# A change to a kernel

A Trainium2 kernel in raw Bass. Each change is traced through the code before it is run; then its result is given, and at the end why.

## The inputs

The reference program's inputs, by name, type and shape:

~~~text
x: float32 [64, 128, 256]
adj: int32 [64, 128, 128]
L0_gnn_ln1_g: float32 [256]
L0_gnn_ln1_b: float32 [256]
L0_gnn_ln2_g: float32 [256]
L0_gnn_ln2_b: float32 [256]
L0_gnn_wq: float32 [256, 256]
L0_gnn_bq: float32 [256]
L0_gnn_wk: float32 [256, 256]
L0_gnn_bk: float32 [256]
L0_gnn_wv: float32 [256, 256]
L0_gnn_bv: float32 [256]
L0_gnn_wo: float32 [256, 256]
L0_gnn_bo: float32 [256]
L0_gnn_w1: float32 [256, 1024]
L0_gnn_b1: float32 [1024]
L0_gnn_w2: float32 [1024, 256]
L0_gnn_b2: float32 [256]
L1_gnn_Wq: float32 [256, 256]
L1_gnn_Wk: float32 [256, 256]
L1_gnn_Wv: float32 [256, 256]
L1_gnn_Wo: float32 [256, 256]
L1_gnn_bo: float32 [256]
L1_gnn_gamma: float32 [256]
L1_gnn_beta: float32 [256]
~~~

## The kernel

This version passes the check below. Parts that the changes do not touch are left out, as marked.

~~~python
import concourse.bass as bass
from concourse import mybir
from contextlib import ExitStack
GRAPHS, NODES, D = 64, 128, 256
HEADS = 8
HD = D // HEADS
HIDDEN = 4 * D
PER = 4
GROUPS = GRAPHS // PER
TOK = PER * NODES
KT = D // 128
HT = HIDDEN // 128
HPT = 128 // HD
EPS = 1e-5
SCALE0 = 1.0 / float(HD) ** 0.5
SCALE1 = 1.0 / float(D) ** 0.5
MASKED = -1.0e30
CONSTS = 4
SPLIT = {n: i + 1 for i, n in enumerate(("wk", "wq", "wv", "wo", "w2", "w1", "qk1", "vo1"))}
ALL = slice(None)
LN_STEPS = 14
def build(nc, x, adj, ln1_g, ln1_b, ln2_g, ln2_b, wq, bq, wk, bk, wv, bv, wo, bo, w1, b1, w2, b2,
          wq1, wk1, wv1, wo1, bo1, gamma, beta, out):
    f32, f32r, i32 = mybir.dt.float32, mybir.dt.float32r, mybir.dt.int32
    ALU, ACT, AX = mybir.AluOpType, mybir.ActivationFunctionType, mybir.AxisListType
# ... lines 26 to 28 left out
    with ExitStack() as ctx:
        def sb(name, shape, dt=f32):
            return ctx.enter_context(nc.sbuf_tensor(name, shape, dt))
        def sem(name):
            return ctx.enter_context(nc.semaphore(name))
        def parts(name, shape):
            return sb(name + "_hi", shape, f32r), sb(name + "_lo", shape, f32r)
# ... lines 36 to 44 left out
        ident = sb("ident", [128, 128])
# ... lines 46 to 54 left out
        nx = sb("nx", [128, PER, D])
        qT = parts("qT", [128, KT, TOK])
        k_diag = parts("k_diag", [128, KT, HPT, TOK])
        v_one = sb("v_one", [128, PER, HEADS, HD + 1])
        p_s = sb("p_s", [128, 2, HEADS, NODES])
        neg_max = sb("neg_max", [128, 2, HEADS])
        pT = sb("pT", [128, 2, HEADS, NODES])
        rsum = sb("rsum", [128, 2, HEADS])
        attn = sb("attn", [128, 2, D])
        bv_cols = attn[:, 0, :].rearrange("p (t n) -> p t n", t=KT)
        attnT = parts("attnT", [128, 2, KT, NODES])
        x1 = sb("x1", [128, PER, D])
        n2T = parts("n2T", [128, KT, TOK])
        h_f = sb("h_f", [128, 2, TOK])
        hT = parts("hT", [128, HT, TOK])
        x2 = sb("x2", [128, PER, D])
        p1 = sb("p1", [128, PER, NODES])
        neg_max1 = sb("neg_max1", [128, PER])
        sum1 = sb("sum1", [128, PER])
        rsum1 = sb("rsum1", [128, PER])
        y = sb("y", [128, PER, D])
        x2T = [part[:, 0:KT, :] for part in hT]
        nxT = [part[:, KT:2 * KT, :] for part in hT]
        x2T_f = p_s[:, 0, :, :].rearrange("p h n -> p (h n)").rearrange("p (t n) -> p t n", t=KT)
        tT = p_s[:, 1, :, :].rearrange("p h n -> p (h n)").rearrange("p (t n) -> p t n", t=KT)
        vo = pT[:, 0, :, :].rearrange("p h n -> p (h n)").rearrange("p (b d) -> p b d", b=PER)
        p1T = pT[:, 1, 0:PER, :]
        raw = {"wk": x1[:, 0:KT, :], "wq": x1[:, KT:2 * KT, :]}
        raw["wv"], raw["wo"] = (h_f[:, i, :].rearrange("p (t n) -> p t n", t=KT) for i in range(2))
        raw["w1"] = pT[:, :, :, :].rearrange("p a h n -> p (a h n)").rearrange("p (t n) -> p t n", t=KT)
        raw["w2"] = p_s[:, :, :, :].rearrange("p a h n -> p (a h n)").rearrange("p (t n) -> p t n", t=HT)
        raw["wq1"], raw["wk1"] = x2[:, 0:KT, :], x2[:, KT:2 * KT, :]
        raw["wv1"], raw["wo1"] = y[:, 0:KT, :], y[:, KT:2 * KT, :]
        l1_T = {"wq1": raw["wv"], "wk1": raw["wo"], "wv1": raw["wq1"]}
        lns = {n: dict(stats=sb(f"stats{n}", [128, PER, 6]), mv=sb(f"mv{n}", [128, PER, 2]),
                       ve=sb(f"ve{n}", [128, PER]), rstd=sb(f"rstd{n}", [128, PER]),
                       shift=sb(f"shift{n}", [128, PER])) for n in (1, 2, 3)}
        bank = [ctx.enter_context(nc.psum_tensor(f"bank{i}", [128, 512], f32)) for i in range(8)]
# ... lines 93 to 110 left out
        pe_x2T = sem("pe_x2T")
# ... lines 112 to 118 left out
        act_pT, act_attnT = sem("act_pT"), sem("act_attnT")
        act_n2T = sem("act_n2T")
        act_h = sem("act_h")
        act_x2T, act_t, act_vo = sem("act_x2T"), sem("act_t"), sem("act_vo")
# ... lines 123 to 126 left out
        dve_pT, dve_r, dve_attn = sem("dve_pT"), sem("dve_r"), sem("dve_attn")
        dve_x1 = sem("dve_x1")
        dve_attnT = sem("dve_attnT")
        dve_n2T = sem("dve_n2T")
        dve_h_hi, dve_h = sem("dve_h_hi"), sem("dve_h")
        dve_x2 = sem("dve_x2")
        dve_x2T_hi, dve_x2T = sem("dve_x2T_hi"), sem("dve_x2T")
# ... lines 134 to 136 left out
        dve_y = sem("dve_y")
# ... lines 138 to 155 left out
        def _(sp):
            def load_x(g):
                sp.wait_ge(ln_dve[1], LN_STEPS * g)
                sp.wait_ge(pool_xbo, g)
                sp.dma_start(xs[:, :, :], x_v[g]).then_inc(x_load, 16)
            def load_adj(g):
                sp.wait_ge(pool_bias, 4 * g)
                sp.dma_start(adj_i[:, :, :], adj_v[g]).then_inc(adj_load, 16)
            def load_weight(n, dst, src):
                sp.dma_start(dst, src.rearrange("(t p) n -> p t n", p=128)).then_inc(w_load[n], 16)
            def store(g):
                sp.wait_ge(pool_out, 2 * g + 2)
                sp.dma_start(out_v[g], y[:, :, :]).then_inc(out_store, 16)
# ... lines 169 to 186 left out
            for half, finished, count in ((0, pool_out, 2 * GROUPS), (1, dve_out, 2)):
                b = slice(2 * half, 2 * half + 2)
                sp.wait_ge(finished, count)
                sp.dma_start(out_v[GROUPS - 1][:, b], y[:, b, :]).then_inc(out_store, 16)
            sp.wait_ge(out_store, 16 * (GROUPS + 1))
        @block.tensor
        def _(pe):
            mm, tr = nc.tensor.matmul, nc.tensor.transpose
            def mm3(out, a, b, first=True, last=True):
                (a_hi, a_lo), (b_hi, b_lo) = a, b
                mm(out, a_hi, b_hi, start=first, stop=False)
                mm(out, a_hi, b_lo, start=False, stop=False)
                return mm(out, a_lo, b_hi, start=False, stop=last)
            def both(p, *index):
                return [part[index] for part in p]
            def shift_columns(dst, w, b, cols_out):
                for m in range(cols_out):
                    for t in range(KT):
                        last = mm(dst[:, m:m + 1], w[:, t, 128 * m:128 * m + 128], b[:, t:t + 1],
                                  start=(t == 0), stop=(t == KT - 1))
                return last
            def shifts_kq():
                pe.wait_ge(ln1_load, LN1_ALL)
                for i, n in enumerate(("wk", "wq")):
                    pe.wait_ge(w_load[n], 16)
                    last = shift_columns(bank[6][:, KT * i:KT * i + KT], raw[n], cols["ln1_b"], KT)
                last.then_inc(pe_shift, 1)
            def shift_v():
                pe.wait_ge(w_load["wv"], 16)
                shift_columns(bank[7][:, 0:KT], raw["wv"], cols["ln1_b"], KT).then_inc(pe_shift, 1)
            def shift_bo():
                pe.wait_ge(dve_shift, 6)
                pe.wait_ge(w_load["wo"], 16)
                for t in range(KT):
                    last = mm(bank[7][:, 0:D], bv_cols[:, t, :], raw["wo"][:, t, :], start=(t == 0), stop=(t == KT - 1))
                last.then_inc(pe_shift, 1)
            def shifts_up():
                pe.wait_ge(dve_shift, 3)
                pe.wait_ge(w_load["w1"], 16)
                pe.wait_ge(col_load, COLS_ALL)
                shift_columns(bank[6], raw["w1"], cols["ln2_b"], HT).then_inc(pe_shift, 1)
            def l1_transpose(i):
                pe.wait_ge(w_load["l1"], L1_ALL)
                pe.wait_ge(dve_shift, 8)
                if i == 2:
                    pe.wait_ge(dve_l1, 1)
                for c in range(KT):
                    for r in range(KT):
                        last = tr(bank[7 - i % 2][:, D * c + 128 * r:D * c + 128 * r + 128],
                                  raw[("wq1", "wk1", "wv1")[i]][:, r, 128 * c:128 * c + 128], ident[:, :])
                last.then_inc(pe_l1, 1)
            def l1_product(k):
                pe.wait_ge(dve_l1, 2 + k)
                n, rhs = (("wq1", l1_T["wk1"]), ("wv1", raw["wo1"]))[k]
                for m in range(KT):
                    for c in range(KT):
                        last = mm(bank[6 + k][:, D * m:D * m + D], l1_T[n][:, c, 128 * m:128 * m + 128],
                                  rhs[:, c, :], start=(c == 0), stop=(c == KT - 1))
                last.then_inc(pe_l1_mm, 1)
            def weights(step):
                if step == 1:
                    l1_transpose(0)
                    l1_transpose(1)
                if step == 2:
                    l1_product(0)
                    l1_transpose(2)
                if step == 3:
                    l1_product(1)
            def nodes(b):
                return slice(128 * b, 128 * b + 128)
            def norm_transpose(g):
                pe.wait_ge(ln_dve[1], LN_STEPS * g + LN_STEPS)
                pe.wait_ge(act_pT, 4 * g)
                pe.wait_ge(dve_pT, 4 * g)
                for t in range(KT):
                    for b in range(PER):
                        last = tr(bank[2 + t][:, nodes(b)], nx[:, b, 128 * t:128 * t + 128], ident[:, :])
                last.then_inc(pe_nxT, 1)
            def project_k(g, m):
                pe.wait_ge(dve_nxT, 2 * g + 2)
                for t in range(KT):
                    last = mm3(bank[2 + m][:, :], both(wk_p, ALL, t, nodes(m)), both(nxT, ALL, t),
                               t == 0, t == KT - 1)
                last.then_inc(pe_k, 1)
            def project_q(g):
                pe.wait_ge(dve_s, 4 * g)
                for m in range(KT):
                    for t in range(KT):
                        last = mm3(bank[m][:, :], both(wq_p, ALL, t, nodes(m)), both(nxT, ALL, t),
                                   t == 0, t == KT - 1)
                    last.then_inc(pe_q, 1)
            def project_v(g):
                pe.wait_ge(dve_attn, 4 * g)
                pe.wait_ge(dve_x1, 4 * g)
                for half in range(2):
                    for b in (2 * half, 2 * half + 1):
                        for t in range(KT):
                            last = mm3(bank[4 + half][:, D * (b % 2):D * (b % 2) + D],
                                       both(nxT, ALL, t, nodes(b)), both(wv_p, ALL, t), t == 0, t == KT - 1)
                    last.then_inc(pe_v, 1)
# ... lines 287 to 295 left out
            def p_transpose(g, b):
                if b > 0:
                    pe.wait_ge(act_pT, 4 * g + b)
                    pe.wait_ge(dve_pT, 4 * g + b)
                for h in range(HEADS):
                    if h % HPT == 0:
# ... lines 302 to 304 left out
            def attend(g, b):
                pe.wait_ge(act_pT, 4 * g + b + 1)
                pe.wait_ge(dve_pT, 4 * g + b + 1)
                pe.wait_ge(act_v, 2 * g + 2)
                pe.wait_ge(dve_attn, 4 * g + b)
# ... lines 310 to 313 left out
            def attn_transpose(g, b):
                pe.wait_ge(dve_attn, 4 * g + b + 1)
                pe.wait_ge(dve_x1, 4 * g + b)
                for t in range(KT):
                    last = tr(bank[5][:, nodes(t)], attn[:, b % 2, 128 * t:128 * t + 128], ident[:, :])
                last.then_inc(pe_attnT, 1)
            def out_project(g, b):
                pe.wait_ge(dve_attnT, 4 * g + b + 1)
                for t in range(KT):
                    last = mm3(bank[5][:, 0:D], both(attnT, ALL, b % 2, t), both(wo_p, ALL, t), t == 0, t == KT - 1)
                last.then_inc(pe_wo, 1)
            def n2_transpose(g):
                pe.wait_ge(ln_dve[2], LN_STEPS * g + LN_STEPS)
                pe.wait_ge(dve_y, 4 * g)
                for t in range(KT):
                    for b in range(PER):
                        last = tr(bank[6 + t][:, nodes(b)], nx[:, b, 128 * t:128 * t + 128], ident[:, :])
                last.then_inc(pe_n2T, 1)
            def mlp_up(g, j):
                if j == 0:
                    pe.wait_ge(dve_n2T, 2 * g + 2)
                elif j >= 2:
                    pe.wait_ge(act_h, HT * g + j - 1)
                for t in range(KT):
                    last = mm3(bank[6 + j % 2][:, :], both(w1_p, ALL, t, nodes(j)), both(n2T, ALL, t),
                               t == 0, t == KT - 1)
                last.then_inc(pe_up, 1)
            def mlp_down(g, b):
                if b < 2:
                    pe.wait_ge(act_h, HT * g + HT - 1 + b)
                else:
                    pe.wait_ge(dve_x2, 4 * g + b - 1)
                for j in range(HT):
                    if b == 0:
                        pe.wait_ge(dve_h, HT * g + j + 1)
                    last = mm3(bank[6 + b % 2][:, 0:D], both(hT, ALL, j, nodes(b)), both(w2_p, ALL, j),
                               j == 0, j == HT - 1)
                last.then_inc(pe_down, 1)
            def x2_transpose(g):
                pe.wait_ge(dve_x2, 4 * g + 4)
                for t in range(KT):
                    for b in range(PER):
                        last = tr(bank[6 + t][:, nodes(b)], x2[:, b, 128 * t:128 * t + 128], ident[:, :])
                last.then_inc(pe_x2T, 1)
            def t_project(g):
                pe.wait_ge(dve_x2T, 2 * g + 2)
                for m in range(KT):
                    for t in range(KT):
                        last = mm3(bank[6 + m][:, :], both(qk1_p, ALL, t, nodes(m)), both(x2T, ALL, t),
                                   t == 0, t == KT - 1)
                    last.then_inc(pe_t, 1)
            def scores1(g):
                pe.wait_ge(act_t, g + 1)
                pe.wait_ge(dve_t, g + 1)
                for b in range(PER):
                    for t in range(KT):
                        last = mm(bank[6][:, nodes(b)], tT[:, t, nodes(b)], x2T_f[:, t, nodes(b)],
                                  start=(t == 0), stop=(t == KT - 1))
                last.then_inc(pe_s1, 1)
            def vo_project(g, half):
                if half == 1:
                    pe.wait_ge(dve_s1, g + 1)
                for b in (2 * half, 2 * half + 1):
                    for t in range(KT):
                        last = mm3(bank[7 - half][:, D * (b % 2):D * (b % 2) + D], both(x2T, ALL, t, nodes(b)),
                                   both(vo1_p, ALL, t), t == 0, t == KT - 1)
                last.then_inc(pe_vo, 1)
            def p1_transpose(g):
                pe.wait_ge(act_p1, 4 * g + 4)
                for b in range(PER):
                    last = tr(bank[0][:, nodes(b)], p1[:, b, :], ident[:, :])
                last.then_inc(pe_p1T, 1)
            def attend1(g):
                pe.wait_ge(dve_p1T, g + 1)
                pe.wait_ge(act_vo, g + 1)
                pe.wait_ge(dve_vo, g + 1)
                for half in range(2):
                    for b in (2 * half, 2 * half + 1):
                        last = mm(bank[6 + half][:, 256 * (b % 2):256 * (b % 2) + 256], p1T[:, b, :], vo[:, b, :],
                                  start=True, stop=True)
                    last.then_inc(pe_av1, 1)
            def turn(gp, ga, gb):
                P, A, B = gp is not None, ga is not None, gb is not None
                if B:
                    for j in range(HT):
                        if A and j == HT - 1:
                            scores(ga, 0)
                        mlp_up(gb, j)
                for k in range(PER + 1):
                    if A and (k or not B) and k < PER:
                        scores(ga, k)
                    if A and k >= 1:
                        p_transpose(ga, k - 1)
                    if A and k >= 2:
                        attn_transpose(ga, k - 2)
                    if B and k < PER:
                        mlp_down(gb, k)
                    if B and k == PER:
                        x2_transpose(gb)
                    if A and not B:
                        weights(k)
                    if A and k >= 1:
                        attend(ga, k - 1)
                    if A and k >= 2:
                        out_project(ga, k - 2)
                if P:
                    norm_transpose(gp)
                if B:
                    t_project(gb)
                if A:
                    attn_transpose(ga, PER - 1)
                if P:
                    project_k(gp, 0)
                if B:
                    scores1(gb)
                if A:
                    out_project(ga, PER - 1)
                if B:
                    vo_project(gb, 0)
                    vo_project(gb, 1)
                    p1_transpose(gb)
                if P:
                    project_k(gp, 1)
                if B:
                    attend1(gb)
                if P:
                    project_q(gp)
                if A:
                    n2_transpose(ga)
                if P:
                    project_v(gp)
            shifts_kq()
            pe.wait_ge(consts, CONSTS)
            norm_transpose(0)
            shift_v()
            for m in range(KT):
                pe.wait_ge(dve_lo, SPLIT["wk"])
                project_k(0, m)
            pe.wait_ge(dve_lo, SPLIT["wq"])
            project_q(0)
            shift_bo()
            pe.wait_ge(dve_lo, SPLIT["wv"])
            project_v(0)
            shifts_up()
            turn(1, 0, None)
            turn(2, 1, 0)
            with pe.Fori(2, GROUPS - 1) as g:
                turn(g + 1, g, g - 1)
            turn(None, GROUPS - 1, GROUPS - 2)
            turn(None, None, GROUPS - 1)
        @block.scalar
        def _(act):
            run = nc.scalar.activation
            for loads, loaded in ((ln1_loads, ln1_load), (col_loads, col_load)):
                for dst, src in loads:
                    with nc.allow_non_contiguous_dma(reason="a bias vector onto partitions"):
                        act.dma_start(dst[:, :], src.rearrange("(t p) -> p t", p=128)).then_inc(loaded, 16)
            def identity(dst, src, **kw):
                return run(dst, src, ACT.Identity, **kw)
            def high(n, w, gain=None):
                act.wait_ge(w_load[n], 16)
                if gain is None:
                    last = run(w[0][:, :, :], raw[n], ACT.Copy)
                else:
                    for t in range(KT):
                        last = run(w[0][:, t, :], raw[n][:, t, :], ACT.Copy, scale=gain[:, t:t + 1])
                last.then_inc(act_hi, 1)
            def weights(step):
                if step == 0:
                    act.wait_ge(dve_lo, SPLIT["w1"])
                if step in (2, 3):
                    k = step - 2
                    w, scale = ((qk1_p, SCALE1), (vo1_p, 1.0))[k]
                    act.wait_ge(pe_l1_mm, 1 + k)
                    run(w[0][:, :, :], bank[6 + k][:, :].rearrange("p (m d) -> p m d", m=KT), ACT.Copy,
                        scale=scale).then_inc(act_hi, 1)
            def nxT_copy(g):
                act.wait_ge(pe_nxT, g + 1)
                for t in range(KT):
                    identity(nxT[0][:, t, :], bank[2 + t][:, :]).then_inc(act_nxT, 1)
            def k_copy(g, m):
                act.wait_ge(pe_k, 2 * g + m + 1)
                if m == 0:
                    act.wait_ge(pe_s, 4 * g)
                for r in range(HPT):
                    s = slice(HD * r, HD * r + HD)
                    run(k_diag[0][s, m, r, :], bank[2 + m][s, :], ACT.Identity, bias=cols["bk"][s, m:m + 1]).then_inc(act_k, 1)
            def q_copy(g):
                for t in range(KT):
                    act.wait_ge(pe_q, 2 * g + t + 1)
                    run(qT[0][:, t, :], bank[t][:, :], ACT.Identity, bias=cols["bq"][:, t:t + 1]).then_inc(act_q, 1)
            def v_copy(g):
                act.wait_ge(pe_av, 4 * g)
                for half in range(2):
                    act.wait_ge(pe_v, 2 * g + half + 1)
                    identity(v_one[:, 2 * half:2 * half + 2, :, 0:HD],
                             bank[4 + half][:, :].rearrange("p (b h d) -> p b h d", b=2, h=HEADS)).then_inc(act_v, 1)
            def exps(g, b):
                act.wait_ge(dve_s, 4 * g + b + 1)
                for h in range(HEADS):
                    last = run(p_s[:, b % 2, h, :], p_s[:, b % 2, h, :], ACT.Exp, scale=-1.0,
                               bias=neg_max[:, b % 2, h:h + 1])
                    if h % HPT == HPT - 1:
                        last.then_inc(act_p, 1)
            def pT_copy(g, b):
                act.wait_ge(pe_pT, 4 * g + b + 1)
                act.wait_ge(pe_av, 4 * g + max(b - 1, 0))
                run(pT[:, b % 2, 0:HPT, :], bank[2][:, :].rearrange("p (h n) -> p h n", h=HPT),
                    ACT.Identity).then_inc(act_pT, 1)
            def attnT_copy(g, b):
                act.wait_ge(pe_attnT, 4 * g + b + 1)
                act.wait_ge(pe_wo, 4 * g + max(b - 1, 0))
                run(attnT[0][:, b % 2, :, :], bank[5][:, 0:D].rearrange("p (t n) -> p t n", t=KT),
                    ACT.Identity).then_inc(act_attnT, 1)
            def n2T_copy(g):
                act.wait_ge(pe_n2T, g + 1)
                for t in range(KT):
                    identity(n2T[0][:, t, :], bank[6 + t][:, :]).then_inc(act_n2T, 1)
            def gelu(g, j):
                act.wait_ge(pe_up, HT * g + j + 1)
                act.wait_ge(dve_h, HT * g + max(j - 1, 0))
                run(h_f[:, j % 2, :], bank[6 + j % 2][:, :], ACT.Gelu, bias=b1_c[:, j:j + 1]).then_inc(act_h, 1)
            def x2T_copy(g):
                act.wait_ge(pe_x2T, g + 1)
                for t in range(KT):
                    identity(x2T_f[:, t, :], bank[6 + t][:, :]).then_inc(act_x2T, 1)
            def t_copy(g):
                act.wait_ge(pe_t, 2 * g + 1)
                run(tT[:, 0, :], bank[6][:, :], ACT.Identity).then_inc(act_t, 1)
            def exps1(g):
                act.wait_ge(dve_s1, g + 1)
                act.wait_ge(dve_r1, g)
                for b in range(PER):
                    run(p1[:, b, :], p1[:, b, :], ACT.Exp, scale=-1.0, bias=neg_max1[:, b:b + 1],
                        accum_out=sum1[:, b:b + 1]).then_inc(act_p1, 1)
            def vo_copy(g):
                act.wait_ge(pe_vo, 2 * g + 1)
                run(vo[:, 0:2, :], bank[7][:, :].rearrange("p (b d) -> p b d", b=2), ACT.Identity).then_inc(act_vo, 1)
            def turn(gp, ga, gb):
                P, A, B = gp is not None, ga is not None, gb is not None
                if B:
                    for j in range(HT):
                        gelu(gb, j)
                for k in range(PER + 1):
                    if A and k >= 1:
                        pT_copy(ga, k - 1)
                    if A and k >= 2:
                        attnT_copy(ga, k - 2)
                    if A and k < PER:
                        exps(ga, k)
                    if A and not B:
                        weights(k)
                if B:
                    x2T_copy(gb)
                if P:
                    nxT_copy(gp)
                if B:
                    t_copy(gb)
                if A:
                    attnT_copy(ga, PER - 1)
                if B:
                    exps1(gb)
                    vo_copy(gb)
                if P:
                    k_copy(gp, 0)
                    k_copy(gp, 1)
                if A:
                    run(gelu_probe[:, :], minus_half[:, 0:1], ACT.Gelu)
                if P:
                    q_copy(gp)
                if A:
                    n2T_copy(ga)
                if P:
                    v_copy(gp)
            act.wait_ge(consts, 3)
            run(gelu_probe[:, :], minus_half[:, 0:1], ACT.Copy)
            act.wait_ge(ln1_load, LN1_ALL)
            high("wk", wk_p, cols["ln1_g"])
            act.wait_ge(dve_shift, 1)
            high("wq", wq_p, ln1_gs)
            nxT_copy(0)
# ... lines 595 to 612 left out
        def _(dve):
            V = nc.vector
            V.memset(v_one[:, :, :, :], 1.0).then_inc(consts, 1)
            V.memset(minus_half[:, :], -0.5).then_inc(consts, 1)
            def low(dst, src, hi, gain=None):
                if gain is None:
                    return V.tensor_tensor(dst, src, hi.bitcast(f32), ALU.subtract)
                return V.scalar_tensor_tensor(out=dst, in0=src, scalar=gain, in1=hi.bitcast(f32),
                                              op0=ALU.mult, op1=ALU.subtract)
            def shifts_kq():
                dve.wait_ge(col_load, COLS_ALL)
                dve.wait_ge(pe_shift, 1)
                V.tensor_tensor(cols["bk"][:, :], bank[6][:, 0:KT], cols["bk"][:, :], ALU.add).then_inc(dve_shift, 1)
                V.tensor_tensor(cols["bq"][:, :], bank[6][:, KT:2 * KT], cols["bq"][:, :], ALU.add).then_inc(dve_shift, 1)
                dve.wait_ge(dve_shift, 3)
                V.tensor_scalar(cols["bq"][:, :], cols["bq"][:, :], SCALE0, None, ALU.mult).then_inc(dve_shift, 1)
            def shift_v():
                dve.wait_ge(pe_shift, 2)
                V.tensor_tensor(cols["bv"][:, :], bank[7][:, 0:KT], cols["bv"][:, :], ALU.add).then_inc(dve_shift, 1)
                dve.wait_ge(dve_shift, 5)
                V.tensor_copy(bv_cols, cols["bv"][:, :, None].to_broadcast([128, KT, 128])).then_inc(dve_shift, 1)
            def shift_bo():
                dve.wait_ge(pe_shift, 3)
                dve.wait_ge(row_load, ROWS_ALL)
                V.tensor_tensor(rows["bo"][:, :], bank[7][:, 0:D], rows["bo"][:, :], ALU.add).then_inc(dve_shift, 1)
            def shifts_up():
                dve.wait_ge(pe_shift, 4)
                V.tensor_tensor(b1_c[:, :], bank[6][:, 0:HT], b1_c[:, :], ALU.add).then_inc(dve_shift, 1)
            def low_weight(n, w, gain=None):
                dve.wait_ge(act_hi, SPLIT[n])
                if gain is None:
                    last = low(w[1][:, :, :], raw[n], w[0][:, :, :])
                else:
                    for t in range(KT):
                        last = low(w[1][:, t, :], raw[n][:, t, :], w[0][:, t, :], gain[:, t:t + 1])
                last.then_inc(dve_lo, 1)
            def l1_copy(i, n):
                dve.wait_ge(pe_l1, 1 + i)
                if i == 0:
                    dve.wait_ge(dve_lo, SPLIT["wo"])
                V.tensor_copy(l1_T[n], bank[7 - i % 2][:, :].rearrange("p (c d) -> p c d", c=KT)).then_inc(dve_l1, 1)
            def l1_low(k, n, w, scale):
                dve.wait_ge(act_hi, SPLIT[n])
                low(w[1][:, :, :], bank[6 + k][:, :].rearrange("p (m d) -> p m d", m=KT), w[0][:, :, :],
                    scale).then_inc(dve_lo, 1)
            def weights(step):
                if step == 0:
                    low_weight("w1", w1_p, cols["ln2_g"])
                    shifts_up()
                    dve.wait_ge(dve_lo, SPLIT["w1"])
                if step == 1:
                    l1_copy(0, "wq1")
                    l1_copy(1, "wk1")
                if step == 2:
                    l1_copy(2, "wv1")
                if step == 3:
                    l1_low(0, "qk1", qk1_p, SCALE1)
                if step == 4:
                    l1_low(1, "vo1", vo1_p, 1.0)
# ... lines 672 to 691 left out
            def moments1(g):
                dve.wait_ge(x_load, 16 * g + 16)
                moments(1, g, xs)
            def norm1(g, first=False):
                if not first:
                    dve.wait_ge(pe_n2T, g - 1)
                normed(1, g, xs, nx)
            def nxT_low(g):
                for t in range(KT):
                    dve.wait_ge(act_nxT, 2 * g + t + 1)
                    low(nxT[1][:, t, :], bank[2 + t][:, :], nxT[0][:, t, :]).then_inc(dve_nxT, 1)
            def low_biased(dst, src, bias, hi):
                return V.scalar_tensor_tensor(out=dst, in0=src, scalar=bias, in1=hi.bitcast(f32),
                                              op0=ALU.add, op1=ALU.subtract)
            def k_low(g, m):
                dve.wait_ge(act_k, 8 * g + 4 * m + 4)
                for r in range(HPT):
                    s = slice(HD * r, HD * r + HD)
                    low_biased(k_diag[1][s, m, r, :], bank[2 + m][s, :], cols["bk"][s, m:m + 1],
                               k_diag[0][s, m, r, :]).then_inc(dve_k, 1)
            def q_low(g):
                for t in range(KT):
                    dve.wait_ge(act_q, 2 * g + t + 1)
                    low_biased(qT[1][:, t, :], bank[t][:, :], cols["bq"][:, t:t + 1], qT[0][:, t, :]).then_inc(dve_q, 1)
            def biased(g, b):
                dve.wait_ge(pe_s, 4 * g + b + 1)
# ... lines 718 to 726 left out
            def pT_copy(g, b):
                dve.wait_ge(pe_pT, 4 * g + b + 1)
                dve.wait_ge(pe_av, 4 * g + max(b - 1, 0))
                V.tensor_copy(pT[:, b % 2, HPT:HEADS, :],
                              bank[3][:, :].rearrange("p (h n) -> p h n", h=HPT)).then_inc(dve_pT, 1)
            def normalise(g, b):
                dve.wait_ge(pe_av, 4 * g + b + 1)
                dve.wait_ge(pe_attnT, 4 * g + max(b - 1, 0))
                av = bank[4][:, 0:HEADS * (HD + 1)].rearrange("p (h d) -> p h d", h=HEADS)
                V.reciprocal(rsum[:, b % 2, :], av[:, :, HD]).then_inc(dve_r, 1)
                dve.wait_ge(dve_r, 4 * g + b + 1)
                V.tensor_tensor(attn[:, b % 2, :].rearrange("p (h d) -> p h d", h=HEADS), av[:, :, 0:HD],
                                rsum[:, b % 2, :, None].to_broadcast([128, HEADS, HD]), ALU.mult).then_inc(dve_attn, 1)
            def residual1(g, b, first=False):
                dve.wait_ge(pe_wo, 4 * g + b + 1)
                if b == 0:
                    dve.wait_ge(pool_xbo, g + 1)
                if not first:
                    dve.wait_ge(dve_x2, 4 * g + b - 3)
                V.tensor_tensor(x1[:, b, :], bank[5][:, 0:D], x_bo[:, b, :], ALU.add).then_inc(dve_x1, 1)
            def moments2(g):
                dve.wait_ge(dve_x1, 4 * g + 4)
                moments(2, g, x1)
            def norm2(g):
                normed(2, g, x1, nx)
            def attnT_low(g, b):
                dve.wait_ge(act_attnT, 4 * g + b + 1)
                dve.wait_ge(pe_wo, 4 * g + max(b - 1, 0))
                low(attnT[1][:, b % 2, :, :], bank[5][:, 0:D].rearrange("p (t n) -> p t n", t=KT),
                    attnT[0][:, b % 2, :, :]).then_inc(dve_attnT, 1)
            def n2T_low(g):
                for t in range(KT):
                    dve.wait_ge(act_n2T, 2 * g + t + 1)
                    low(n2T[1][:, t, :], bank[6 + t][:, :], n2T[0][:, t, :]).then_inc(dve_n2T, 1)
            def h_split(g, j):
                dve.wait_ge(act_h, HT * g + j + 1)
                V.tensor_copy(hT[0][:, j, :], h_f[:, j % 2, :]).then_inc(dve_h_hi, 1)
                dve.wait_ge(dve_h_hi, HT * g + j + 1)
                low(hT[1][:, j, :], h_f[:, j % 2, :], hT[0][:, j, :]).then_inc(dve_h, 1)
            def residual2(g, b):
                dve.wait_ge(pe_down, 4 * g + b + 1)
                if b == 0:
                    dve.wait_ge(pool_x1b, g + 1)
                    dve.wait_ge(dve_y, 4 * g)
                V.tensor_tensor(x2[:, b, :], bank[6 + b % 2][:, 0:D], x1[:, b, :], ALU.add).then_inc(dve_x2, 1)
            def x2T_split(g):
                for t in range(KT):
                    dve.wait_ge(act_x2T, 2 * g + t + 1)
                    V.tensor_copy(x2T[0][:, t, :], x2T_f[:, t, :]).then_inc(dve_x2T_hi, 1)
                    dve.wait_ge(dve_x2T_hi, 2 * g + t + 1)
                    low(x2T[1][:, t, :], x2T_f[:, t, :], x2T[0][:, t, :]).then_inc(dve_x2T, 1)
            def t_copy(g):
                dve.wait_ge(pe_t, 2 * g + 2)
                V.tensor_copy(tT[:, 1, :], bank[7][:, :]).then_inc(dve_t, 1)
            def biased1(g):
                dve.wait_ge(pe_s1, g + 1)
                dve.wait_ge(pool_pen1, g + 1)
                dve.wait_ge(pe_p1T, g)
                dve.sem_inc(stand_dve, 1)
                for b in range(PER):
                    last = V.tensor_tensor_reduce(p1[:, b, :], bank[6][:, NODES * b:NODES * b + NODES],
                                                  pen1[:, b, :], -1.0, -3.0 * MASKED, ALU.add, ALU.min, neg_max1[:, b:b + 1])
                last.then_inc(dve_s1, 1)
            def vo_copy(g):
                dve.wait_ge(pe_vo, 2 * g + 2)
                V.tensor_copy(vo[:, 2:4, :], bank[6][:, :].rearrange("p (b d) -> p b d", b=2)).then_inc(dve_vo, 1)
            def p1T_copy(g):
                dve.wait_ge(pe_p1T, g + 1)
                V.tensor_copy(p1T, bank[0][:, :].rearrange("p (b n) -> p b n", b=PER)).then_inc(dve_p1T, 1)
                dve.wait_ge(act_p1, 4 * g + 4)
                V.reciprocal(rsum1[:, :], sum1[:, :]).then_inc(dve_r1, 1)
            def residual3(g):
# ... lines 799 to 801 left out
                for b in range(PER):
                    if b % 2 == 0:
                        dve.wait_ge(pe_av1, 2 * g + b // 2 + 1)
                    V.scalar_tensor_tensor(out=y[:, b, :], in0=bank[6 + b // 2][:, D * (b % 2):D * (b % 2) + D],
                                           scalar=rsum1[:, b:b + 1], in1=x2[:, b, :],
                                           op0=ALU.mult, op1=ALU.add).then_inc(dve_y, 1)
            def moments3(g):
                dve.wait_ge(dve_y, 4 * g + 4)
                moments(3, g, y)
            def norm3(g):
                normed(3, g, y, y)
            def finish_last():
                half = y[:, 2:4, :]
                dve.wait_ge(ln_dve[3], LN_STEPS * GROUPS)
                V.tensor_tensor(half, half, rows["gamma"][:, None, :].to_broadcast([128, 2, D]), ALU.mult).then_inc(dve_out, 1)
                dve.wait_ge(dve_out, 1)
                V.tensor_tensor(half, half, rows["beta"][:, None, :].to_broadcast([128, 2, D]), ALU.add).then_inc(dve_out, 1)
            def turn(gp, ga, gb, gc):
                P, A, B, C = gp is not None, ga is not None, gb is not None, gc is not None
                if B:
                    for j in range(HT):
                        if A and j == 2:
                            q_low(ga)
                        if A and j == HT - 1:
                            biased(ga, 0)
                        h_split(gb, j)
                for k in range(PER + 1):
                    if A and (k or not B) and k < PER:
                        biased(ga, k)
                    if A and k >= 1:
                        pT_copy(ga, k - 1)
                    if A and k >= 2:
                        attnT_low(ga, k - 2)
                    if A and not B:
                        weights(k)
                    if P and k == 0:
                        moments1(gp)
                    if C and k == 1:
                        moments3(gc)
                    if B and k < PER:
                        residual2(gb, k)
                    if B and k == PER:
                        x2T_split(gb)
                    if A and k >= 1:
                        normalise(ga, k - 1)
                    if A and k >= 2:
                        residual1(ga, k - 2, not B)
                    if P and k == 1:
                        norm1(gp)
                    if C and k == 2:
                        norm3(gc)
                if P:
                    nxT_low(gp)
                if B:
                    t_copy(gb)
                if A:
                    attnT_low(ga, PER - 1)
                if B:
                    biased1(gb)
                if A:
                    residual1(ga, PER - 1, not B)
                    moments2(ga)
                if B:
                    vo_copy(gb)
                    p1T_copy(gb)
                if A:
                    norm2(ga)
                if B:
                    residual3(gb)
                if P:
                    k_low(gp, 0)
                if A:
                    n2T_low(ga)
                if P:
                    k_low(gp, 1)
            moments1(0)
            dve.wait_ge(ln1_load, LN1_ALL)
            V.tensor_scalar(ln1_gs[:, :], cols["ln1_g"][:, :], SCALE0, None, ALU.mult).then_inc(dve_shift, 1)
            norm1(0, first=True)
            low_weight("wk", wk_p, cols["ln1_g"])
            nxT_low(0)
            shifts_kq()
# ... lines 884 to 905 left out
        def _(pool):
            P = nc.gpsimd
            P.memset(ident[:, :], 0.0).then_inc(consts, 1)
            pool.wait_ge(consts, 3)
            P.affine_select(out=ident[:, :], in_=ident[:, :], compare_op=ALU.not_equal, fill=1.0, base=0,
                            pattern=[[-1, 128]], channel_multiplier=1).then_inc(consts, 1)
            P.memset(k_diag[0][:, :, :, :].bitcast(f32), 0.0).then_inc(k_zero, 1)
            def rstd(n, g):
                pool.wait_ge(ln_dve[n], LN_STEPS * g + 9)
                P.tensor_tensor(lns[n]["rstd"][:, :], lns[n]["ve"][:, :], minus_half[:, :], ALU.pow).then_inc(ln_pool[n], 1)
            def bias(g):
                pool.wait_ge(adj_load, 16 * g + 16)
                pool.wait_ge(pool_pen1, g)
                pool.sem_inc(stand_pool, 1)
                P.tensor_copy(adj_f[:, :, :], adj_i[:, :, :]).then_inc(pool_adj, 1)
                pool.wait_ge(pool_adj, g + 1)
                pool.sem_inc(stand_pool, 1)
                P.tensor_scalar(pen0, adj_f[:, :, :], 0.0, MASKED, ALU.is_le, ALU.mult).then_inc(pool_bias, 1)
                pool.wait_ge(dve_s, 4 * g)
                pool.sem_inc(stand_pool, 1)
                P.tensor_scalar(bias0[:, :, :], adj_f[:, :, :], 0.1, None, ALU.mult).then_inc(pool_bias, 1)
                pool.wait_ge(pool_bias, 4 * g + 2)
                P.tensor_tensor(bias0[:, :, :], bias0[:, :, :], adj_f[:, :, :], ALU.mult).then_inc(pool_bias, 1)
                pool.wait_ge(pool_bias, 4 * g + 3)
                P.tensor_tensor(bias0[:, :, :], bias0[:, :, :], pen0, ALU.add).then_inc(pool_bias, 1)
            def x_plus_bo(g):
                pool.wait_ge(x_load, 16 * g + 16)
                pool.wait_ge(dve_x1, 4 * g)
                P.tensor_tensor(x_bo[:, :, :], xs[:, :, :],
                                rows["bo"][:, None, :].to_broadcast([128, PER, D]), ALU.add).then_inc(pool_xbo, 1)
            def mask1(g):
                pool.wait_ge(dve_s1, g)
                pool.sem_inc(stand_pool, 1)
                P.tensor_scalar(pen1[:, :, :], adj_f[:, :, :], 0.0, MASKED, ALU.is_equal, ALU.mult).then_inc(pool_pen1, 1)
            def x1_plus_b2(g):
                pool.wait_ge(ln_dve[2], LN_STEPS * g + LN_STEPS)
                P.tensor_tensor(x1[:, :, :], x1[:, :, :],
                                rows["b2"][:, None, :].to_broadcast([128, PER, D]), ALU.add).then_inc(pool_x1b, 1)
            def x2_plus_bo(g):
                pool.wait_ge(pe_x2T, g + 1)
                P.tensor_tensor(x2[:, :, :], x2[:, :, :],
                                rows["bo1"][:, None, :].to_broadcast([128, PER, D]), ALU.add).then_inc(pool_x2b, 1)
            def finish(g, graphs=PER):
                pool.wait_ge(ln_dve[3], LN_STEPS * g + LN_STEPS - PER + graphs)
                P.tensor_tensor(y[:, 0:graphs, :], y[:, 0:graphs, :],
                                rows["gamma"][:, None, :].to_broadcast([128, graphs, D]), ALU.mult).then_inc(pool_out, 1)
                pool.wait_ge(pool_out, 2 * g + 1)
                P.tensor_tensor(y[:, 0:graphs, :], y[:, 0:graphs, :],
                                rows["beta"][:, None, :].to_broadcast([128, graphs, D]), ALU.add).then_inc(pool_out, 1)
            def turn(gp, ga, gb, gc):
                P, A, B, C = gp is not None, ga is not None, gb is not None, gc is not None
                if P:
                    rstd(1, gp)
                if C:
                    rstd(3, gc)
                    finish(gc)
                if B:
                    x2_plus_bo(gb)
                if A:
                    rstd(2, ga)
                    x1_plus_b2(ga)
                if P:
                    x_plus_bo(gp)
                if A:
                    mask1(ga)
                if P:
                    bias(gp)
            rstd(1, 0)
            P.memset(k_diag[1][:, :, :, :].bitcast(f32), 0.0).then_inc(k_zero, 1)
            bias(0)
            pool.wait_ge(dve_shift, 7)
            x_plus_bo(0)
            turn(1, 0, None, None)
            turn(2, 1, 0, None)
            turn(3, 2, 1, 0)
            with pool.Fori(3, GROUPS - 1) as g:
                turn(g + 1, g, g - 1, g - 2)
            turn(None, GROUPS - 1, GROUPS - 2, GROUPS - 3)
            turn(None, None, GROUPS - 1, GROUPS - 2)
            rstd(3, GROUPS - 1)
            finish(GROUPS - 1, PER // 2)
_INS = ['x', 'adj', 'L0_gnn_ln1_g', 'L0_gnn_ln1_b', 'L0_gnn_ln2_g', 'L0_gnn_ln2_b', 'L0_gnn_wq', 'L0_gnn_bq',
# ... lines 988 to 990 left out
def kernel(**inputs):
# ... lines 992 to 997 left out
    for name in _INS:
        a = _np.ascontiguousarray(inputs[name])
        arrays[f"in_{name}"] = a
        args.append(nc.dram_tensor(f"in_{name}", a.shape, _mybir.dt.from_np(a.dtype), kind="ExternalInput").ap())
    args.append(nc.dram_tensor("out_0", (GRAPHS, NODES, D), _mybir.dt.float32, kind="ExternalOutput").ap())
# ... lines 1003 to 1006 left out
~~~

## The check

Each version is built for the chip and then run in the instruction-level simulator with its race detector on. The run must end, and the outputs must be finite and agree with the reference within bounds. A version can fail by a data race, a semaphore race, a deadlock, NaN or inf, wrong values, a read of memory that it has not written, or a refusal by the build. The simulator fills memory that was never written with NaN and refuses most reads of bytes that still belong to an earlier tile.

## Change 1, to the kernel above

~~~diff
--- before.py
+++ after.py
@@ -75,6 +75,7 @@
         y = sb("y", [128, PER, D])
         x2T = [part[:, 0:KT, :] for part in hT]
         nxT = [part[:, KT:2 * KT, :] for part in hT]
+        last_x2T = qT
         x2T_f = p_s[:, 0, :, :].rearrange("p h n -> p (h n)").rearrange("p (t n) -> p t n", t=KT)
         tT = p_s[:, 1, :, :].rearrange("p h n -> p (h n)").rearrange("p (t n) -> p t n", t=KT)
         vo = pT[:, 0, :, :].rearrange("p h n -> p (h n)").rearrange("p (b d) -> p b d", b=PER)
@@ -244,6 +245,8 @@
                                   rhs[:, c, :], start=(c == 0), stop=(c == KT - 1))
                 last.then_inc(pe_l1_mm, 1)
             def weights(step):
+                if step == 0:
+                    shifts_up()
                 if step == 1:
                     l1_transpose(0)
                     l1_transpose(1)
@@ -322,12 +325,16 @@
                 for t in range(KT):
                     last = mm3(bank[5][:, 0:D], both(attnT, ALL, b % 2, t), both(wo_p, ALL, t), t == 0, t == KT - 1)
                 last.then_inc(pe_wo, 1)
-            def n2_transpose(g):
+            def n2_transpose(g, first_bank):
                 pe.wait_ge(ln_dve[2], LN_STEPS * g + LN_STEPS)
-                pe.wait_ge(dve_y, 4 * g)
+                if first_bank == 6:
+                    pe.wait_ge(dve_y, 4 * g)
+                else:
+                    pe.wait_ge(act_pT, 4 * g + 4)
+                    pe.wait_ge(dve_pT, 4 * g + 4)
                 for t in range(KT):
                     for b in range(PER):
-                        last = tr(bank[6 + t][:, nodes(b)], nx[:, b, 128 * t:128 * t + 128], ident[:, :])
+                        last = tr(bank[first_bank + t][:, nodes(b)], nx[:, b, 128 * t:128 * t + 128], ident[:, :])
                 last.then_inc(pe_n2T, 1)
             def mlp_up(g, j):
                 if j == 0:
@@ -355,8 +362,13 @@
                     for b in range(PER):
                         last = tr(bank[6 + t][:, nodes(b)], x2[:, b, 128 * t:128 * t + 128], ident[:, :])
                 last.then_inc(pe_x2T, 1)
-            def t_project(g):
-                pe.wait_ge(dve_x2T, 2 * g + 2)
+            def last_x2_transpose(b):
+                pe.wait_ge(dve_x2, 4 * (GROUPS - 1) + b + 1)
+                for t in range(KT):
+                    last = tr(bank[2 + b][:, nodes(t)], x2[:, b, 128 * t:128 * t + 128], ident[:, :])
+                last.then_inc(pe_x2T, 1)
+            def t_project(g, x2T, steps):
+                pe.wait_ge(dve_x2T, 2 * g + steps)
                 for m in range(KT):
                     for t in range(KT):
                         last = mm3(bank[6 + m][:, :], both(qk1_p, ALL, t, nodes(m)), both(x2T, ALL, t),
@@ -370,7 +382,7 @@
                         last = mm(bank[6][:, nodes(b)], tT[:, t, nodes(b)], x2T_f[:, t, nodes(b)],
                                   start=(t == 0), stop=(t == KT - 1))
                 last.then_inc(pe_s1, 1)
-            def vo_project(g, half):
+            def vo_project(g, half, x2T):
                 if half == 1:
                     pe.wait_ge(dve_s1, g + 1)
                 for b in (2 * half, 2 * half + 1):
@@ -394,6 +406,7 @@
                     last.then_inc(pe_av1, 1)
             def turn(gp, ga, gb):
                 P, A, B = gp is not None, ga is not None, gb is not None
+                xT, steps = (x2T, KT) if A else (last_x2T, PER)
                 if B:
                     for j in range(HT):
                         if A and j == HT - 1:
@@ -408,8 +421,10 @@
                         attn_transpose(ga, k - 2)
                     if B and k < PER:
                         mlp_down(gb, k)
-                    if B and k == PER:
+                    if B and A and k == PER:
                         x2_transpose(gb)
+                    if B and not A and k >= 1:
+                        last_x2_transpose(k - 1)
                     if A and not B:
                         weights(k)
                     if A and k >= 1:
@@ -419,7 +434,7 @@
                 if P:
                     norm_transpose(gp)
                 if B:
-                    t_project(gb)
+                    t_project(gb, xT, steps)
                 if A:
                     attn_transpose(ga, PER - 1)
                 if P:
@@ -429,8 +444,8 @@
                 if A:
                     out_project(ga, PER - 1)
                 if B:
-                    vo_project(gb, 0)
-                    vo_project(gb, 1)
+                    vo_project(gb, 0, xT)
+                    vo_project(gb, 1, xT)
                     p1_transpose(gb)
                 if P:
                     project_k(gp, 1)
@@ -439,7 +454,7 @@
                 if P:
                     project_q(gp)
                 if A:
-                    n2_transpose(ga)
+                    n2_transpose(ga, 6 if P else 2)
                 if P:
                     project_v(gp)
             shifts_kq()
@@ -454,7 +469,6 @@
             shift_bo()
             pe.wait_ge(dve_lo, SPLIT["wv"])
             project_v(0)
-            shifts_up()
             turn(1, 0, None)
             turn(2, 1, 0)
             with pe.Fori(2, GROUPS - 1) as g:
@@ -525,10 +539,10 @@
                 act.wait_ge(pe_wo, 4 * g + max(b - 1, 0))
                 run(attnT[0][:, b % 2, :, :], bank[5][:, 0:D].rearrange("p (t n) -> p t n", t=KT),
                     ACT.Identity).then_inc(act_attnT, 1)
-            def n2T_copy(g):
+            def n2T_copy(g, first_bank):
                 act.wait_ge(pe_n2T, g + 1)
                 for t in range(KT):
-                    identity(n2T[0][:, t, :], bank[6 + t][:, :]).then_inc(act_n2T, 1)
+                    identity(n2T[0][:, t, :], bank[first_bank + t][:, :]).then_inc(act_n2T, 1)
             def gelu(g, j):
                 act.wait_ge(pe_up, HT * g + j + 1)
                 act.wait_ge(dve_h, HT * g + max(j - 1, 0))
@@ -537,6 +551,10 @@
                 act.wait_ge(pe_x2T, g + 1)
                 for t in range(KT):
                     identity(x2T_f[:, t, :], bank[6 + t][:, :]).then_inc(act_x2T, 1)
+            def last_x2T_copy(b):
+                act.wait_ge(pe_x2T, GROUPS + b)
+                identity(x2T_f[:, :, NODES * b:NODES * b + NODES],
+                         bank[2 + b][:, 0:D].rearrange("p (t n) -> p t n", t=KT)).then_inc(act_x2T, 1)
             def t_copy(g):
                 act.wait_ge(pe_t, 2 * g + 1)
                 run(tT[:, 0, :], bank[6][:, :], ACT.Identity).then_inc(act_t, 1)
@@ -563,8 +581,11 @@
                         exps(ga, k)
                     if A and not B:
                         weights(k)
-                if B:
+                if B and A:
                     x2T_copy(gb)
+                if B and not A:
+                    for b in range(PER):
+                        last_x2T_copy(b)
                 if P:
                     nxT_copy(gp)
                 if B:
@@ -582,7 +603,7 @@
                 if P:
                     q_copy(gp)
                 if A:
-                    n2T_copy(ga)
+                    n2T_copy(ga, 6 if P else 2)
                 if P:
                     v_copy(gp)
             act.wait_ge(consts, 3)
@@ -754,10 +775,10 @@
                 dve.wait_ge(pe_wo, 4 * g + max(b - 1, 0))
                 low(attnT[1][:, b % 2, :, :], bank[5][:, 0:D].rearrange("p (t n) -> p t n", t=KT),
                     attnT[0][:, b % 2, :, :]).then_inc(dve_attnT, 1)
-            def n2T_low(g):
+            def n2T_low(g, first_bank):
                 for t in range(KT):
                     dve.wait_ge(act_n2T, 2 * g + t + 1)
-                    low(n2T[1][:, t, :], bank[6 + t][:, :], n2T[0][:, t, :]).then_inc(dve_n2T, 1)
+                    low(n2T[1][:, t, :], bank[first_bank + t][:, :], n2T[0][:, t, :]).then_inc(dve_n2T, 1)
             def h_split(g, j):
                 dve.wait_ge(act_h, HT * g + j + 1)
                 V.tensor_copy(hT[0][:, j, :], h_f[:, j % 2, :]).then_inc(dve_h_hi, 1)
@@ -775,6 +796,12 @@
                     V.tensor_copy(x2T[0][:, t, :], x2T_f[:, t, :]).then_inc(dve_x2T_hi, 1)
                     dve.wait_ge(dve_x2T_hi, 2 * g + t + 1)
                     low(x2T[1][:, t, :], x2T_f[:, t, :], x2T[0][:, t, :]).then_inc(dve_x2T, 1)
+            def last_x2T_split(b):
+                count, n = 2 * (GROUPS - 1) + b + 1, slice(NODES * b, NODES * b + NODES)
+                dve.wait_ge(act_x2T, count)
+                V.tensor_copy(last_x2T[0][:, :, n], x2T_f[:, :, n]).then_inc(dve_x2T_hi, 1)
+                dve.wait_ge(dve_x2T_hi, count)
+                low(last_x2T[1][:, :, n], x2T_f[:, :, n], last_x2T[0][:, :, n]).then_inc(dve_x2T, 1)
             def t_copy(g):
                 dve.wait_ge(pe_t, 2 * g + 2)
                 V.tensor_copy(tT[:, 1, :], bank[7][:, :]).then_inc(dve_t, 1)
@@ -840,8 +867,10 @@
                         moments3(gc)
                     if B and k < PER:
                         residual2(gb, k)
-                    if B and k == PER:
+                    if B and A and k == PER:
                         x2T_split(gb)
+                    if B and not A and k >= 1:
+                        last_x2T_split(k - 1)
                     if A and k >= 1:
                         normalise(ga, k - 1)
                     if A and k >= 2:
@@ -871,7 +900,7 @@
                 if P:
                     k_low(gp, 0)
                 if A:
-                    n2T_low(ga)
+                    n2T_low(ga, 6 if P else 2)
                 if P:
                     k_low(gp, 1)
             moments1(0)
@@ -941,8 +970,8 @@
                 pool.wait_ge(ln_dve[2], LN_STEPS * g + LN_STEPS)
                 P.tensor_tensor(x1[:, :, :], x1[:, :, :],
                                 rows["b2"][:, None, :].to_broadcast([128, PER, D]), ALU.add).then_inc(pool_x1b, 1)
-            def x2_plus_bo(g):
-                pool.wait_ge(pe_x2T, g + 1)
+            def x2_plus_bo(g, steps):
+                pool.wait_ge(pe_x2T, g + steps)
                 P.tensor_tensor(x2[:, :, :], x2[:, :, :],
                                 rows["bo1"][:, None, :].to_broadcast([128, PER, D]), ALU.add).then_inc(pool_x2b, 1)
             def finish(g, graphs=PER):
@@ -960,7 +989,7 @@
                     rstd(3, gc)
                     finish(gc)
                 if B:
-                    x2_plus_bo(gb)
+                    x2_plus_bo(gb, 1 if A else PER)
                 if A:
                     rstd(2, ga)
                     x1_plus_b2(ga)
~~~

### Trace

1. Hunks in order.
- `last_x2T = qT`: new name for the f32r pair `qT`, [128, 2, 512].
- PE `weights(0)` calls `shifts_up()` (bank 6, `pe_shift`). A later hunk drops the call before `turn(1, 0, None)`.
- `n2_transpose`, `n2T_copy` and `n2T_low` take `first_bank`: 6 if P, else 2. The wait becomes `act_pT`/`dve_pT` when it is 2.
- PE `last_x2_transpose(b)`: bank 2+b, `pe_x2T`. `t_project` takes `x2T, steps`; `vo_project` takes `x2T`.
- PE `turn`: selects `xT, steps` by A; with B and no A, transposes run at k >= 1.
- ACT `last_x2T_copy(b)`: bank 2+b to `x2T_f`, `act_x2T`.
- DVE `last_x2T_split(b)`: `x2T_f` to `qT`, `dve_x2T_hi`, `dve_x2T`.
- Pool `x2_plus_bo(g, steps)`: waits `pe_x2T >= g + steps`.

2. Constants: GROUPS=16, PER=4, KT=2, HT=8. B without A happens only in `turn(None, None, 15)`. A without B happens only in `turn(1, 0, None)`. A without P happens only in `turn(None, 15, 14)`.

3. Moved `shifts_up`. PE now runs project_v(0), scores(0,0), shifts_up, scores(0,1). Is it still the fourth `pe_shift` increment? shifts_kq, shift_v and shift_bo come before it in the prologue, so it is. DVE at k=0 runs `biased(0,0)`, which waits `pe_s >= 1`, then `weights(0)`, whose `shifts_up` waits `pe_shift >= 4`. PE supplies them in that order. Could scores(0,0) need the result of shifts_up? The body of scores is left out; but DVE's shifts_up already stood behind `biased(0,0)`, which waits for scores(0,0), so such a need would have hung before.

4. Operands of the moved read. `raw["w1"]` is all of `pT`. Its first overwriters are ACT and DVE `pT_copy(0,0)`, both behind `pe_pT >= 1`. `p_transpose(0,0)` sits at k=1 on PE, after shifts_up; matmuls complete in program order on TensorE (the Trainium skill, "TensorE: Matmul & The Clock Gate"), so the weight read is over. The waits that moved with it are `dve_shift >= 3`, w1 and COLS. Bank 6 was last read by DVE shifts_kq (counts 2 and 3), so `dve_shift >= 3` releases it. The next writer of bank 6 is `l1_transpose(1)`, after `l1_transpose(0)` waits `dve_shift >= 8`, the increment of DVE's own shifts_up. scores(0,0) loses the `dve_shift >= 3` wait, yet shift_bo already waited for 6.

5. `n2_transpose(15, 2)`, writing banks 2 and 3. Their last contents come from p_transpose(15,3), read by ACT and DVE `pT_copy(15,3)`. The waits are `act_pT >= 64` and `dve_pT >= 64`, each the final count for group 15. With P None there is no norm_transpose or project_k in that turn. ACT and DVE pick the same `6 if P else 2`, so all three agree. `nx` readiness still hangs on `ln_dve[2] >= 14*15+14`.

6. The removed `dve_y >= 4g` wait also protected banks 6 and 7 from residual3(14) readers. Does mlp_up(15,0) overwrite bank 6 too early? It waits `dve_n2T >= 32`. DVE issues `residual3(gb)` before `n2T_low(ga)` in that turn, and VectorE is strict FIFO, with the next op not starting until the pipe has emptied, apart from exceptions that the Trainium skill's VectorE page lists for unheld instructions. Does the count at the end of n2T_low cover residual3's reads? The second n2T_low also waits on `act_n2T`, and completion of one DVE instruction covering its predecessors is the same ordering `biased1` uses with a single increment on its last op. The bank reads of residual3 precede two full [128,512] subtractions. mlp_up(15,1) on bank 7 follows the same wait in PE order. ACT's last reads there, t_copy(14) and vo_copy(14), were waited for by scores1 and attend1.

7. ACT's n2T_copy(15) may now overlap residual3(14). It writes `n2T[0]`; the readers mlp_up(14) are earlier on PE than n2_transpose(15), whose `pe_n2T` ACT awaits. It reads banks 2 and 3 while residual3 reads 6 and 7, so there is no shared bank.

8. Banks of `last_x2_transpose`: b=0..3 gives 2, 3, 4, 5, columns 0..255. Banks 2 and 3: n2T readers ended with `dve_n2T >= 32`, awaited in mlp_up(15,0). Bank 4: normalise(15,3) ended with `dve_attn >= 64`, awaited in attn_transpose(15,3). Bank 5: attnT readers ended before out_project(15,3) by `dve_attnT >= 64`, and its result was read by residual1(15,3), `dve_x1` 64. `moments2` waits `dve_x1 >= 64` before any ln_dve[2] count that n2_transpose(15) needs, although the increments inside moments and normed are left out. All four banks are free.

9. Counts in the last turn. `pe_x2T` stands at 15 after groups 0..14, then goes 16, 17, 18, 19; ACT waits `GROUPS + b` = 16..19. `act_x2T` stands at 30, then 31..34; DVE waits `2*15 + b + 1` = 31..34. `dve_x2T_hi` follows 31..34 with the same waits. `t_project` waits 30+4 = 34. Pool waits 15+4 = 19, so x2 is changed only after all transposes have read it. For middle g, steps is 2 on PE and 1 on Pool, the old values.

10. Can the last turn lock? PE: down(0); down(1), tr(0); down(2), tr(1); down(3), tr(2); tr(3). DVE: residual2(0); residual2(1), split(0); residual2(2), split(1); residual2(3), split(2); split(3). tr(0) needs `dve_x2 >= 61`, produced at k=0. down(2) needs 61 and down(3) needs 62, given by residual2(1) ahead of split(0). split(0) needs ACT copy 0, which follows gelu(15,7). gelu needs `dve_h` from h_split, all before k=0. Each request points to earlier work.

11. `x2T_f` is `p_s[:, 0]`. Its readers p_transpose(15,2) and scores1(14) are earlier on PE than tr(0). DVE's reads in x2T_split(14) ended before t_project(14). Shapes: destination [128,2,128], source bank [:,0:256] as t=2, n=128. While DVE reads columns n of block b, ACT writes block b+1; the spans interleave over t, but the bytes are disjoint.

12. `qT` as destination. Last readers are scores(15,0..3), on PE before tr(0); DVE's write follows through `pe_x2T`, then `act_x2T`. ACT's q_copy(15) is ordered by the same ACT count. Why not hT: down(1..3) still read it, and `qT` avoids that. All 512 columns of both parts are written before 34. `both(xT, ALL, t)` indexes handles as it does `n2T`. The tensor_copy f32 to f32r and subtract match x2T_split.

13. Banks 6 and 7 at t_project(15): the last reads are residual2(15,2) and (15,3). `dve_x2T >= 34` follows both, and split(3) itself goes through two waits after residual2(3). tT in `p_s[:, 1]` is written after `pe_t`, past p_transpose(15,3). residual3's hidden first waits keep their unchanged `pool_x2b` count if they use it; that part is left out.

14. Weighing. No fault was met in counts, names, shapes or bank ownership. The riskiest new access is mlp_up(15,0) writing bank 6 after the dropped `dve_y` wait, closed by `pe.wait_ge(dve_n2T, 2 * g + 2)` with n2T_low behind residual3 on DVE. Second is the reuse of `qT`, closed by the chain through `act_x2T`. The forecast is that the version passes.

Verdict before the run: it passes the check (chance of passing: 88 in 100).

### Result

The version passed the check.

## Why change 1 passed

A near version failed with a data race:

~~~text
PsumBankConflict: PSUM bank conflict (core 0): PE WRITE(bank2) and the earlier Activation READ(bank2) both use PSUM bank 2, partitions 0-31, and nothing orders them: the earlier instruction is Activation instruction #1182 and engine PE is only synchronized with Activation instructions through #1181.
Prior Instruction I-2767 : ACT Activation wait:S[pe_x2T]>=16 out=[dt.float32@p_s_set:[[2048, 128], [1, 128]]] in=[dt.float32@bank2_set:[[512, 128], [1, 128]], 0, 1, 0] func=ActivationFunctionType.Identity  update:S[act_x2T]++1
[cut]
~~~

From that version to this one (the hunks that bear on the fault; 6 others are left out):

~~~diff
--- before.py
+++ after.py
@@ -81,6 +81,4 @@
         vo = pT[:, 0, :, :].rearrange("p h n -> p (h n)").rearrange("p (b d) -> p b d", b=PER)
         p1T = pT[:, 1, 0:PER, :]
-        x2T_steps = [(6, slice(0, TOK))]
-        last_x2T_steps = [(2, slice(NODES * b, NODES * b + NODES)) for b in range(PER)]
         raw = {"wk": x1[:, 0:KT, :], "wq": x1[:, KT:2 * KT, :]}
         raw["wv"], raw["wo"] = (h_f[:, i, :].rearrange("p (t n) -> p t n", t=KT) for i in range(2))
@@ -359,12 +357,17 @@
                                j == 0, j == HT - 1)
                 last.then_inc(pe_down, 1)
-            def x2_transpose(g, graphs=range(PER), first_bank=6):
-                pe.wait_ge(dve_x2, 4 * g + graphs[-1] + 1)
-                for t in range(KT):
-                    for b in graphs:
-                        last = tr(bank[first_bank + t][:, nodes(b)], x2[:, b, 128 * t:128 * t + 128], ident[:, :])
+            def x2_transpose(g):
+                pe.wait_ge(dve_x2, 4 * g + 4)
+                for t in range(KT):
+                    for b in range(PER):
+                        last = tr(bank[6 + t][:, nodes(b)], x2[:, b, 128 * t:128 * t + 128], ident[:, :])
+                last.then_inc(pe_x2T, 1)
+            def last_x2_transpose(b):
+                pe.wait_ge(dve_x2, 4 * (GROUPS - 1) + b + 1)
+                for t in range(KT):
+                    last = tr(bank[2 + b][:, nodes(t)], x2[:, b, 128 * t:128 * t + 128], ident[:, :])
                 last.then_inc(pe_x2T, 1)
             def t_project(g, x2T, steps):
-                pe.wait_ge(dve_x2T, 2 * g + 2 * len(steps))
+                pe.wait_ge(dve_x2T, 2 * g + steps)
                 for m in range(KT):
                     for t in range(KT):
@@ -422,5 +425,5 @@
                         x2_transpose(gb)
                     if B and not A and k >= 1:
-                        x2_transpose(gb, [k - 1], 2)
+                        last_x2_transpose(k - 1)
                     if A and not B:
                         weights(k)
@@ -545,9 +548,12 @@
                 act.wait_ge(dve_h, HT * g + max(j - 1, 0))
                 run(h_f[:, j % 2, :], bank[6 + j % 2][:, :], ACT.Gelu, bias=b1_c[:, j:j + 1]).then_inc(act_h, 1)
-            def x2T_copy(g, steps):
-                for i, (first_bank, cols_in) in enumerate(steps):
-                    act.wait_ge(pe_x2T, g + i + 1)
-                    for t in range(KT):
-                        identity(x2T_f[:, t, cols_in], bank[first_bank + t][:, cols_in]).then_inc(act_x2T, 1)
+            def x2T_copy(g):
+                act.wait_ge(pe_x2T, g + 1)
+                for t in range(KT):
+                    identity(x2T_f[:, t, :], bank[6 + t][:, :]).then_inc(act_x2T, 1)
+            def last_x2T_copy(b):
+                act.wait_ge(pe_x2T, GROUPS + b)
+                identity(x2T_f[:, :, NODES * b:NODES * b + NODES],
+                         bank[2 + b][:, 0:D].rearrange("p (t n) -> p t n", t=KT)).then_inc(act_x2T, 1)
             def t_copy(g):
                 act.wait_ge(pe_t, 2 * g + 1)
~~~

The easiest place to break is the last turn's block-by-block transpose of x2. PE issues the transpose of block b+1 behind only `pe.wait_ge(dve_x2, 4 * (GROUPS - 1) + b + 1)`, a DVE count. Nothing there waits for ACT's copy of block b. ACT reaches those copies only after its gelus, and a copy of block b may still be reading when the next transpose writes.

What keeps it right is `bank[2 + b][:, nodes(t)]`: blocks 0 to 3 use banks 2, 3, 4 and 5. ACT reads the matching `bank[2 + b][:, 0:D]`, so no block shares a bank with another.

The near version called `x2_transpose(gb, [k - 1], 2)`, which wrote `bank[first_bank + t][:, nodes(b)]`: banks 2 and 3 for every block, at different columns. The message prints the ACT read of 128 columns of bank2 with `wait:S[pe_x2T]>=16`, which is block 0's copy with t=0. The PE write is not printed; it is likely block 1's transpose.

Disjoint columns do not help. The message counts the conflict by bank and partitions, and the Trainium skill's PSUM page says two engines in one bank and quadrant at once collide, also at disjoint columns. The older contents of banks 2 to 4 are released by the earlier PE waits on `dve_n2T` and `dve_attn`. PE has no wait for `dve_x1` at 64 there; bank 5 is released through its wait on `ln_dve[2]`, which DVE's `moments2` puts behind `dve_x1` at 64.

The trace in hindsight. The forecast was right. Step 8 decided it: it sets out banks 2, 3, 4, 5 and shows that their earlier readers have finished. It did not ask whether the transpose of block b+1 could meet ACT's copy of block b. The distinct banks it listed answer that, but the step never says so, and step 14 ranks `mlp_up(15,0)` and `qT` as the riskiest instead. One detail of step 12 is false: `down(1)` comes before the transpose of block 0 on PE, so it has finished when the first split writes, and only `down(2)` and `down(3)` may still read `hT`. The reason for avoiding `hT` stands. Recounted: `pe_x2T` 16 to 19, `act_x2T` 31 to 34, `t_project` 34, `dve_shift` 8.

Steps 3, 5, 8, 11, 12 and 13 touch scores, p_transpose, moments, normed or residual3, which are partly left out. The pass settles for the checker the doubts of steps 6 and 13; it shows nothing about a chip.

To carry over. When a whole-tile transpose is split into blocks that another engine drains block by block, check each block's write against the drain of the block before it, by PSUM bank and not by column. Where no wait, direct or through another engine, covers a block's drain, a later block needs another bank or quadrant.
